# A change to a kernel

A Trainium2 kernel in raw Bass. Each change is traced through the code before it is run; then its result is given, and at the end why.

## The inputs

From the reference program:

~~~python
kernel_name = 'mk_vit_tower_d2_tok_img768_r4_172b73'
~~~

The reference program's inputs, by name, type and shape:

~~~text
x: float32 [128, 3, 64, 64]
L0_tok_ln_gamma: float32 [3840]
L0_tok_ln_beta: float32 [3840]
L0_tok_W: float32 [192, 3840]
L0_tok_b: float32 [192]
L0_attn_w_qkv: float32 [576, 192]
L0_attn_b_qkv: float32 [576]
L0_attn_w_proj: float32 [192, 192]
L0_attn_b_proj: float32 [192]
L0_ffn_gate_w: float32 [192, 4]
L0_ffn_gate_b: float32 [4]
L0_ffn_gate_center: float32 [4]
L0_ffn_w1: float32 [4, 192, 768]
L0_ffn_b1: float32 [4, 768]
L0_ffn_w2: float32 [4, 768, 192]
L0_ffn_b2: float32 [4, 192]
L1_attn_w_key: float32 [512, 192]
L1_attn_w_value: float32 [512, 192]
L1_attn_w_query: float32 [512, 192]
L1_attn_w_gate: float32 [8, 192]
L1_attn_w_out: float32 [192, 512]
L1_ffn_w_fc: float32 [192, 6144]
L1_ffn_w_proj: float32 [6144, 192]
L1_ffn_w_gate: float32 [192, 8]
~~~

## The kernel

This version passes the check below. Parts that the changes do not touch are left out, as marked.

~~~python
from contextlib import ExitStack
import concourse.bass as bass
from concourse import mybir
F32 = mybir.dt.float32
BF16 = mybir.dt.bfloat16
I32 = mybir.dt.int32
I16 = mybir.dt.int16
U32 = mybir.dt.uint32
ALU = mybir.AluOpType
ACT = mybir.ActivationFunctionType
AX = mybir.AxisListType
IMGS, CH, SIDE = 128, 3, 64
PATCH = 16
GRID = SIDE // PATCH
NTOK = GRID * GRID
TOKS = IMGS * NTOK
DIM = 192
BLK = 8
NB = SIDE // BLK
BFEAT = CH * BLK * BLK
NCHUNK = 2 * 4 * CH
HEADS, HD = 12, 16
K1 = DIM - 128
ROUND = 12582912.0
BIASES = 8
LN_EPS = 1e-5
FQ_EPS = 1.1920929e-07
BANK_HEADS = [[0, 1, 8, 9], [2, 3, 10, 11], [4, 5], [6, 7]]
HEAD_AT = [0, 4, 8, 10]
SLOT_OF = {h: HEAD_AT[r] + s for r in range(4) for s, h in enumerate(BANK_HEADS[r])}
E0, E1 = 4, 8
HID = 768
HCH = HID // 128
UPW = HID + HID // 2
# ... lines 35 to 37 left out
C_ID, C_TRI, C_ONE = 0, 128, 256
C_PA, C_PB, C_KE, C_KO = 384, 385, 386, 387
C_DEC, C_SEL = 388, 404
C_IOTA = 420
C_TILE = 428
C_P = 468
C_IOTA128 = 471
C_SEG = C_IOTA128 + 128
C_END = C_SEG + E0 * 16 + E1 * 32
COLS = (-1, 1, 0, 2)
TRIPLES = [(P, b) for b in COLS for P in range(2)]
def inner(b):
    return b in (0, 1)
def w_chunk(P, b):
    return 12 * P + 3 * (b + 1)
def build(nc, x_strips, x_blocks, tok_w, tok_w_un, tok_gb, tok_b, consts, qkv_w, qkv_b, proj_w, proj_b,
          gate0_w, gate0_b, ffn0_a, ffn0_b, ffn0_2, ffn0_b2, lin_q, lin_kT, lin_vT, lin_oT, lin_gT,
          gate1_w, ffn1_a, ffn1_b, ffn1_2, rows0, rows1, made0, made1, out):
    with ExitStack() as ctx:
        def sb(name, shape, dt=F32):
            return ctx.enter_context(nc.sbuf_tensor(name, shape, dt))
        sems = {}
        def sem(name):
            if name not in sems:
                sems[name] = ctx.enter_context(nc.semaphore(name))
            return sems[name]
        cst = sb("cst", [128, C_END])
        h = sb("h", [128, NTOK, DIM])
# ... lines 66 to 69 left out
        stat = sb("stat", [128, 512])
        def view(off, shape, dt=F32, parts=slice(0, 128)):
            words = 1
            for n in shape:
# ... lines 74 to 83 left out
            if len(shape) == 4:
                v = v.rearrange("p (a b c d) -> p a b c d", a=shape[0], b=shape[1], c=shape[2])
            return v
        ident = cst[:, C_ID:C_ID + 128]
        ones = cst[:, C_ONE:C_ONE + 128]
        mask_a, mask_b = cst[:, C_PA:C_PA + 1], cst[:, C_PB:C_PB + 1]
        mask_ke, mask_ko = cst[:, C_KE:C_KE + 1], cst[:, C_KO:C_KO + 1]
        at = 0
# ... lines 92 to 94 left out
        wg = view(at, [NCHUNK, DIM]); at += NCHUNK * DIM
        blkbuf = view(at, [4, 4, BFEAT]); at += 16 * BFEAT
        sum_g = view(at, [6, DIM]); at += 6 * DIM
        sum_b = view(at, [6, DIM]); at += 6 * DIM
        prod = view(at, [6, DIM]); at += 6 * DIM
        grid = view(at, [10, 10, 6]); at += 600
        gb = view(at, [60]); at += 60
        assert at <= 33024
        tok_bc = sb("tok_bc", [128, 2, DIM])
        tok_b_row = sb("tok_b_row", [1, DIM])
        wnat = sb("wnat", [128, 7, DIM])
        wT0 = sb("wT0", [128, 576])
        wT1 = sb("wT1", [K1 + 1, 576])
        wp_bf = sb("wp_bf", [96, 2, DIM], BF16)
        wpT0 = sb("wpT0", [128, DIM], BF16)
        wpT1 = sb("wpT1", [K1, DIM], BF16)
        proj_b_row = sb("proj_b_row", [1, DIM])
        wrow = sb("wrow", [96, 2, 2, 128])
        low = sb("low", [128, 5, DIM])
        identb_sb = sb("identb", [128, 128], BF16)
        pbc = sb("pbc", [128, 2, DIM])
        f0_at = 21504
        F1 = dict(n=1, E=E1, sel=2, tiles=TILES1, rows=K1, w1a=ffn1_a, w1b=ffn1_b, w2=view(0, [E1 * HCH * DIM]),
                  seg=C_SEG + E0 * 16, src=rows1, made=made1)
        F0 = dict(n=0, E=E0, sel=1, tiles=TILES0, rows=K1 + 1, w1a=ffn0_a, w1b=ffn0_b, w2=view(f0_at, [E0 * HCH * DIM]),
                  seg=C_SEG, src=rows0, made=made0)
        b2_all = view(f0_at + E0 * HCH * DIM, [E0 * DIM])
        up_at = f0_at + E0 * HCH * DIM + E0 * DIM
        w_up = view(up_at, [4, UPW])
        assert up_at + 4 * UPW <= 33024
        b1_rows = sb("b1_rows", [E0 * HCH, 128])
        b1_all = sb("b1_all", [128, E0 * HCH])
        gate_w0 = [sb("gate0_w0", [128, E0]), sb("gate1_w0", [128, E1])]
        gate_w1 = [sb("gate0_w1", [K1 + 1, E0]), sb("gate1_w1", [K1, E1])]
        gate_c = sb("gate_c", [K1 + 1, E0])
        rt = sb("rt", [128, 1664])
        from_i = sb("from_i", [128, 40], I32)
# ... lines 132 to 142 left out
        at = E1 * HCH * DIM
# ... lines 144 to 158 left out
        PT = view(at, [TOKS]); at += TOKS
        ltmp = view(at, [64]); at += 64
        assert at <= f0_at
        def steps_of(eng, tiles, step):
            turns = (tiles - 8) // 4
            for k in range(4):
                step(k, k, 0)
            with eng.Fori(1, 1 + turns) as j:
                for u in range(4):
                    step(4 * j + u, u, j)
            for k in range(4 + 4 * turns, tiles):
                step(k, k % 4, k // 4)
        def in_tile(F):
            per = 16 * F["sel"]
            return xT1[:, 512:512 + per * F["tiles"]].bitcast(BF16).rearrange("p (c a k) -> p c a k", c=per, a=2)
        def at_least(eng, s, value):
            if not isinstance(value, int) or value > 0:
                eng.wait_ge(s, value)
        kk0 = view(0, [64, 64]); kk1 = view(4096, [64, 64])
        q0 = view(8192, [TOKS]); q1 = view(10240, [TOKS])
        S = view(12288, [16, HEADS * 16])
# ... lines 180 to 191 left out
        ps = ctx.enter_context(nc.psum_tensor("ps", [128, 8, 512], F32))
        half_ps = [ps[:, b:b + 3, :].rearrange("p a b -> p (a b)") for b in (0, 5)]
        block = ctx.enter_context(nc.Block())
        def tok_ps(t):
            i, j = t // GRID, t % GRID
            return ps[:, 2 * i + j // 2, DIM * (j % 2):DIM * (j % 2) + DIM]
        @block.sync
        def _(sp):
            def weights_in(b):
                if inner(b):
                    sp.dma_start(w_un[:, 3 * b:3 * b + 3, :], tok_w_un[:, 3 * b:3 * b + 3, :]).then_inc(sem(f"w_in{b}"), 16)
                for P in range(2):
                    k = w_chunk(P, b)
                    sp.dma_start(w_sh[:, k:k + 3, :], tok_w[:, k:k + 3, :]).then_inc(sem(f"w_in{b}"), 16)
            def blocks_in(start, end):
                for m in range(start, end):
                    if m >= 4:
                        sp.wait_ge(sem("blk_read"), m - 3)
                    sp.dma_start(blkbuf[:, m % 4], x_blocks[:, 4 * m:4 * m + 4, :]).then_inc(sem(f"blk_in{m % 4}"), 16)
# ... lines 211 to 225 left out
            for tile, part, row, n in ((0, 0, 0, 128), (1, 0, 192, 128), (2, 0, 128, 64), (2, 64, 320, 64),
                                       (3, 0, 384, 128), (4, 0, 512, 64)):
                sp.dma_start(wnat[part:part + n, tile, :], qkv_w[row:row + n, :]).then_inc(sem("wnat_in"), 16)
                col = 128 * tile + part
                sp.dma_start(wT1[K1:K1 + 1, col:col + n], qkv_b[:, row:row + n]).then_inc(sem("bias_in"), 16)
            for c in range(2):
                sp.dma_start(wnat[0:96, 5 + c, :], proj_w[96 * c:96 * c + 96, :]).then_inc(sem("wnat_in"), 16)
            sp.dma_start(proj_b_row[:], proj_b).then_inc(sem("bias_in"), 16)
            sp.dma_start(b1_rows[:], ffn0_b[K1:K1 + 1, :].rearrange("o (a b) -> (o a) b", b=128)).then_inc(sem("bias_in"), 16)
# ... lines 235 to 239 left out
            def rows_out(F):
                for i in range(4):
                    sp.wait_ge(sem("xn_ready"), 4 * (1 + 2 * F["n"]) + i + 1)
                    sp.dma_start(F["src"].rearrange("(b t) c -> b t c", t=NTOK)[:, 4 * i:4 * i + 4, :],
                                 xn[:, 4 * i:4 * i + 4, :]).then_inc(sem(f"rows_out{F['n']}"), 16)
            def up_weights(F):
                n = F["n"]
                sp.wait_ge(sem(f"tiles_ready{n}"), 1)
                for k in range(F["tiles"]):
                    if k >= 4:
                        sp.wait_ge(sem(f"a_ps{n}"), 2 * (k - 3))
                    e = sp.value_load(te_i[0:1, 0, k:k + 1], min_val=0, max_val=HID * (F["E"] - 1))
                    sp.dma_start(w_up[:, k % 4, 0:HID], F["w1a"][:, bass.ds(e, HID)]).then_inc(sem(f"up_in{n}{k % 4}"), 16)
                    for half in range(2):
                        sp.dma_start(w_up[64 * half:64 * half + 64, k % 4, HID:UPW],
                                     F["w1b"][0:K1, bass.ds(e + half * (HID // 2), HID // 2)]).then_inc(sem(f"up_in{n}{k % 4}"), 16)
            def outputs_in(F):
                n = F["n"]
                for u in range(4):
                    sp.wait_ge(sem(f"y_st{n}{u}"), 16 * ((F["tiles"] + 3 - u) // 4))
                for s in range(F["sel"]):
                    made = F["made"][TOKS * s:TOKS * s + TOKS, :].rearrange("(b t) c -> b t c", t=NTOK)
                    for i in range(4):
                        sp.dma_start(got[s][:, 4 * i:4 * i + 4, :], made[:, 4 * i:4 * i + 4, :]).then_inc(sem(f"back{n}_{4 * s + i}"), 16)
            sp.wait_ge(sem("wTr_ready"), 4)
            sp.dma_start(F0["w2"], ffn0_2).then_inc(sem("ffn_in0"), 16)
            sp.dma_start(b2_all, ffn0_b2.to_broadcast([128, E0 * DIM])).then_inc(sem("b2_in"), 16)
            rows_out(F0)
            up_weights(F0)
# ... lines 269 to 272 left out
                             (wvT1[0:K1], lin_vT[128:DIM]), (woT, lin_oT), (wgT0, lin_gT[0:128]), (wgT1[0:K1], lin_gT[128:DIM])):
                sp.dma_start(dst, src).then_inc(sem("lin_in"), 16)
            outputs_in(F0)
            rows_out(F1)
            up_weights(F1)
            outputs_in(F1)
            sp.wait_ge(sem("h_final"), 1)
            sp.dma_start(out, h[:]).then_inc(sem("out_done"), 16)
            sp.wait_ge(sem("out_done"), 16)
        @block.gpsimd
        def _(pool):
            steps = [0]
            def link(ins):
                steps[0] += 1
                ins.then_inc(sem("pool_step"), 1)
                pool.wait_ge(sem("pool_step"), steps[0])
            pool.memset(xT1[K1:K1 + 1, :], 1.0).then_inc(sem("ones_row"), 1)
            pool.wait_ge(sem("ones_row"), 1)
            pool.memset(wnat[64:128, 4, :], 0.0).then_inc(sem("wnat_set"), 1)
            pool.wait_ge(sem("wnat_set"), 1)
            link(pool.memset(grid, 0.0))
            pool.memset(grid[:, :, :, 0:6:3], float(BFEAT // 2)).then_inc(sem("grid_set"), 1)
            pool.wait_ge(sem("grid_set"), 1)
            pool.wait_ge(sem("gb_in"), 16)
            for b in COLS:
                pool.wait_ge(sem(f"w_in{b}"), 48 if inner(b) else 32)
            pool.wait_ge(sem("wg_scaled"), len(TRIPLES))
            pool.wait_ge(sem("wg_added"), 4)
            for n, (P, b) in enumerate(TRIPLES):
                k = w_chunk(P, b)
                half = slice(3 * P, 3 * P + 3)
                beta = gb[:, 30 + k:33 + k].unsqueeze(2).to_broadcast([128, 3, DIM])
                link(pool.tensor_tensor((prod if n > 1 else sum_b)[:, half], w_sh[:, k:k + 3, :], beta, ALU.mult))
                if n > 1:
                    link(pool.tensor_tensor(sum_b[:, half], sum_b[:, half], prod[:, half], ALU.add))
                if n > 1:
                    link(pool.tensor_tensor(sum_g[:, half], sum_g[:, half], wg[:, k:k + 3, :], ALU.add))
                else:
                    link(pool.tensor_copy(sum_g[:, half], wg[:, k:k + 3, :]))
            beta = gb[:, 54:60].unsqueeze(2).to_broadcast([128, 6, DIM])
            link(pool.tensor_tensor(prod, w_un, beta, ALU.mult))
            link(pool.tensor_tensor(sum_b, sum_b, prod, ALU.add))
# ... lines 315 to 318 left out
            def exchange(F):
                n, N = F["n"], F["tiles"]
                def load(k):
                    pool.indirect_dma_start(sx[:, k % 4], None, F["src"],
                                            bass.IndirectOffsetOnAxis(from_i[:, k:k + 1], 0)).then_inc(sem(f"sx_in{n}{k % 4}"), 16)
# ... lines 324 to 341 left out
        def _(act):
# ... lines 343 to 356 left out
            def transposed(stage):
                for i in range(4):
                    act.wait_ge(sem("xT_ps"), 4 * stage + i + 1)
                    act.activation(xT0[:].rearrange("p (b t) -> p b t", t=NTOK)[:, :, 4 * i:4 * i + 4],
                                   ps[:, 2 * (i % 2), :].rearrange("p (j b) -> p b j", j=4),
                                   ACT.Copy).then_inc(sem("xT0_ready"), 1)
            transposed(0)
            def queries(tb):
                cols = slice(512 * tb, 512 * tb + 512)
                n = 3 * tb
                act.wait_ge(sem("qkv_ps"), n + 1)
                act.activation(q0[:, cols], ps[:, 4 + n % 4, :], ACT.Copy).then_inc(sem("qk_act"), 1)
                n += 2
                act.wait_ge(sem("qkv_ps"), n + 1)
                act.activation(q1[0:64, cols], ps[0:64, 4 + n % 4, :], ACT.Copy).then_inc(sem("qk_act"), 1)
            def values(start, end):
                for n in range(12 + start, 12 + end):
                    act.wait_ge(sem("qkv_ps"), n + 1)
                    act.activation(v_sb[:, 2 * (n - 12):2 * (n - 12) + 2, :],
                                   ps[:, 4 + n % 4, 0:2 * DIM].rearrange("p (a b) -> p a b", a=2),
                                   ACT.Copy, scale=0.5).then_inc(sem("v_act"), 1)
            def scores(g):
                act.wait_ge(sem("s_ps"), g + 1)
                for r in range(4):
                    w = 16 * len(BANK_HEADS[r])
                    ins = act.activation(S[:, 4 * g:4 * g + 4, 16 * HEAD_AT[r]:16 * HEAD_AT[r] + w],
                                         ps[:, r, 0:4 * w].rearrange("p (t c) -> p t c", t=4), ACT.Copy, scale=mask_a)
                ins.then_inc(sem("s_act"), 1)
# ... lines 385 to 399 left out
            def powers(part):
                act.wait_ge(sem("q_ready"), part + 1)
                act.activation(half_ps[part].bitcast(I32), qf[:, 1536 * part:1536 * part + 1536], ACT.Copy,
                               scale=-8388608.0, bias=157.0 * 8388608.0).then_inc(sem("power_ready"), 1)
            def guess(part):
                act.wait_ge(sem("exp_int"), part + 1)
                act.activation(half_ps[part], Em[:, 1536 * part:1536 * part + 1536], ACT.Ln, scale=2.0 ** -30).then_inc(sem("ln_out"), 1)
                act.wait_ge(sem("ln_out"), part + 1)
                act.activation(half_ps[part], half_ps[part], ACT.Exp, scale=-1.0).then_inc(sem("guess"), 1)
# ... lines 409 to 462 left out
        def _(pe):
            def transposes(stage, i, banks):
                pe.wait_ge(sem("xn_ready"), 4 * stage + i + 1)
                if i >= 2:
                    pe.wait_ge(sem("xT0_ready"), 4 * stage + i - 1)
                    pe.wait_ge(sem("xT1_ready"), 4 * stage + i - 1)
                for j in range(4):
                    pe.transpose(ps[:, 2 * (i % 2), 128 * j:128 * j + 128], xn[:, 4 * i + j, 0:128], ident)
                for j in range(4):
                    mm = pe.transpose(ps[0:K1, 2 * (i % 2) + 1, 128 * j:128 * j + 128], xn[:, 4 * i + j, 128:DIM], ident)
                mm.then_inc(sem("xT_ps"), 1)
            def spread(n, bank):
                pe.wait_ge(sem("mm_ready"), n + 1)
                pe.transpose(ps[0:2, bank + 1, 384:512], stat[:, 0:2], ident).then_inc(sem("mmT_ps"), 1)
                pe.wait_ge(sem("mm_diag"), n + 1)
                pe.matmul(ps[:, bank, 384:386], ones[0:2, :], stat[0:2, 4:6], start=True, stop=True).then_inc(sem("mm_ps"), 1)
            opened, left = set(), {}
            for P in range(2):
# ... lines 481 to 484 left out
            def part(i, j, P, b, c):
                strip = i + P
                rows = slice(64, 128) if strip == 0 else slice(0, 64) if strip == GRID else slice(0, 128)
                t, bank = 4 * i + j, 2 * i + j // 2
                left[t] -= 1
                mm = pe.matmul(tok_ps(t), xs[rows, strip % GRID, 2 * j + b, 128 * c:128 * c + 128], wg[rows, w_chunk(P, b) + c, :],
                               start=bank not in opened, stop=left[t] == 0, skip_group_check=True)
                opened.add(bank)
                return mm
            def columns(b):
                return [(c, j) for c in range(CH) for j in range(GRID) if 0 <= 2 * j + b < NB]
# ... lines 496 to 505 left out
            for i, P in ((0, 1), (1, 0), (1, 1), (2, 0), (2, 1), (3, 0)):
# ... lines 507 to 510 left out
                for b in COLS:
                    if (i, P, b) == (1, 1, 0):
# ... lines 513 to 516 left out
                        pe.matmul(ps[:, 5, 0:DIM], ones, sum_b[:, 0, :], start=True, stop=False)
                        pe.matmul(ps[:, 5, 0:DIM], ones[0:1, :], tok_b_row[:], start=False, stop=True).then_inc(sem("tok_bc_ps"), 1)
                    if (i, P, b) == (3, 0, 2):
                        pe.wait_ge(sem("tok_out"), 8)
                        pe.wait_ge(sem("wfq_ready"), 1)
                        for c, kw in ((0, slice(0, 128)), (1, slice(128, DIM))):
                            for t in range(5):
# ... lines 524 to 537 left out
            pe.wait_ge(sem("ones_row"), 1)
            pe.wait_ge(sem("tok_out"), 16)
            def bank_free(m):
                if m < 12:
                    pe.wait_ge(sem("qk_act"), sum(x % 3 != 1 for x in range(m + 1)))
                    if m:
                        pe.wait_ge(sem("k_dve"), sum(x % 3 != 0 for x in range(m + 1)))
                else:
                    pe.wait_ge(sem("v_act"), m - 11)
            def qk(tb):
                for mt in range(3):
                    n = 3 * tb + mt
                    if n >= 4:
                        bank_free(n - 4)
                    cols = slice(512 * tb, 512 * tb + 512)
                    pe.matmul(ps[:, 4 + n % 4, :], wT0[:, 128 * mt:128 * mt + 128], xT0[:, cols], start=True, stop=False)
                    pe.matmul(ps[:, 4 + n % 4, :], wT1[:, 128 * mt:128 * mt + 128], xT1[0:K1 + 1, cols], start=False,
                              stop=True).then_inc(sem("qkv_ps"), 1)
            def values(start, end):
                for n in range(12 + start, 12 + end):
                    bank_free(n - 4)
                    for u in range(2):
                        cols = slice(128 * (2 * (n - 12) + u), 128 * (2 * (n - 12) + u) + 128)
                        o = ps[:, 4 + n % 4, DIM * u:DIM * u + DIM]
                        pe.matmul(o, xT0[:, cols], wT0[:, 384:576], start=True, stop=False)
                        mm = pe.matmul(o, xT1[0:K1 + 1, cols], wT1[:, 384:576], start=False, stop=True)
                    mm.then_inc(sem("qkv_ps"), 1)
            def scores(g):
                pe.wait_ge(sem("qk_act"), 2 * g + 2)
                pe.wait_ge(sem("k_dve"), 2 * g + 2)
                if g:
                    pe.wait_ge(sem("s_dve"), g)
                for tl in range(4):
                    for j in range(4):
                        col = 128 * (4 * g + tl) + 32 * j
                        for chunk in range(2):
                            for r in range(4 if chunk == 0 else 2):
                                rows = slice(32 * r, 32 * r + 32)
                                nh = len(BANK_HEADS[r])
                                o = ps[32 * j:32 * j + 32, r, 0:128 * nh].rearrange(
                                    "p (a t s m) -> p a t s m", a=2, t=4, s=nh)[:, :, tl, 2 * chunk:2 * chunk + 2, :]
                                mm = pe.matmul(o.rearrange("p a s m -> p s a m"), (q1 if chunk else q0)[rows, col:col + 32],
                                               (kk1 if chunk else kk0)[rows, col // 32, :].rearrange("p (s a m) -> p s a m", s=2, a=2),
                                               start=True, stop=True, skip_group_check=True)
                mm.then_inc(sem("s_ps"), 1)
# ... lines 583 to 595 left out
            for tq in range(4):
                pe.wait_ge(sem("wTr_ready"), tq + 1)
                for tt in range(4):
                    T = 4 * tq + tt
# ... lines 600 to 606 left out
            spread(1, 6)
            pe.wait_ge(sem("wproj_ready"), 1)
            pe.wait_ge(sem("aq_ready"), 1)
            pe.wait_ge(sem("aq_act"), 1)
# ... lines 611 to 619 left out
            pe.transpose(ps[:, 5, 256:256 + E0 * HCH], b1_rows[:], ident[0:E0 * HCH, 0:E0 * HCH])
            pe.matmul(ps[:, 5, 0:DIM], ones[0:1, :], proj_b_row[:], start=True, stop=True).then_inc(sem("wp_ps"), 1)
            for tq in range(4):
                for j in range(4):
# ... lines 624 to 638 left out
            def router(F):
# ... lines 640 to 645 left out
                def logits(i):
                    pe.wait_ge(sem("xT0_ready"), 4 * (1 + 2 * n) + i + 1)
                    pe.wait_ge(sem("xT1_ready"), 4 * (1 + 2 * n) + i + 1)
                    for t in range(4 * i, 4 * i + 4):
                        pe.matmul(ps[:, 4, E * t:E * t + E], x0[:, :, t], gate_w0[n][:], start=True, stop=False)
                        mm = pe.matmul(ps[:, 4, E * t:E * t + E], x1[:, :, t], gate_w1[n][:], start=False, stop=True)
                    return mm
# ... lines 653 to 661 left out
                pe.matmul(ps[:, 5, 0:cols], cst[:, C_TRI:C_TRI + 128], oh, start=True, stop=True)
                pe.matmul(ps[:, 6, 0:cols], ones, oh, start=True, stop=True).then_inc(sem("rank_ps"), 1)
                pe.wait_ge(sem(f"hot{n}"), 1)
                for c in range(16 * F["sel"]):
                    mm = pe.matmul(ps[:, 7, 0:2 * F["tiles"]], place[:, c, :], in_tile(F)[:, c].rearrange("p a k -> p (a k)"),
                                   start=(c == 0), stop=(c == 16 * F["sel"] - 1))
# ... lines 668 to 670 left out
                def turn(k, u, fourth_k):
                    pe.wait_ge(sem(f"sx_in{n}{u}"), 16 * fourth_k + 16)
                    at_least(pe, sem(f"x_out{n}"), k)
                    pe.transpose(ps[:, 0, 0:128], sx[:, u, 0:128], ident)
                    pe.transpose(ps[0:K1, 0, 128:256], sx[:, u, 128:DIM], ident).then_inc(sem(f"x_ps{n}"), 1)
# ... lines 676 to 681 left out
                    def o(c):
                        return ps[:, 1 + 2 * u + c // 3, 128 * (c % 3):128 * (c % 3) + 128]
# ... lines 684 to 748 left out
        def _(dve):
            steps = [0]
            def link(ins):
                steps[0] += 1
                ins.then_inc(sem("dve_step"), 1)
                dve.wait_ge(sem("dve_step"), steps[0])
            def rsqrt(y, v, a, b):
                link(dve.tensor_scalar(a.bitcast(U32), v.bitcast(U32), 1, None, ALU.logical_shift_right))
                link(dve.tensor_scalar(y.bitcast(I32), a.bitcast(I32), -1.0, float(0x5F3759DF), ALU.mult, ALU.add))
                for _ in range(4):
                    link(dve.scalar_tensor_tensor(a, y, -0.5, y, ALU.mult, ALU.mult))
                    link(dve.tensor_tensor(b, a, v, ALU.mult))
                    link(dve.scalar_tensor_tensor(y, b, 1.5, y, ALU.add, ALU.mult))
            def layer_norm(i, inc):
                st = stat[:, 16:40].rearrange("p (a b) -> p a b", a=4)
                mv = stat[:, 40:48].rearrange("p (a b) -> p a b", a=4)
                for j in range(4):
                    ins = dve.bn_stats(st[:, j], h[:, 4 * i + j, :])
                link(ins)
                for j in range(4):
                    ins = dve.bn_aggr(mv[:, j], st[:, j])
                link(ins)
                ve, a, b, y = (stat[:, 48 + 4 * n:52 + 4 * n] for n in range(4))
                link(dve.tensor_scalar(ve, mv[:, :, 1], LN_EPS, None, ALU.add))
                rsqrt(y, ve, a, b)
                for j in range(4):
                    ins = dve.tensor_scalar(xn[:, 4 * i + j, :], h[:, 4 * i + j, :], mv[:, j, 0:1], y[:, j:j + 1],
                                            ALU.subtract, ALU.mult)
                ins.then_inc(sem(inc), 1)
            st = stat[:, 288:384].rearrange("p (a b) -> p a b", a=NTOK)
            def ln_stats(start, end):
                for t in range(start, end):
                    ins = dve.bn_stats(st[:, t], h[:, t, :])
                return ins
            def layer_norms(ins):
                mv = stat[:, 384:416].rearrange("p (a b) -> p a b", a=NTOK)
# ... lines 785 to 795 left out
            def transposed(stage):
                for i in range(4):
                    dve.wait_ge(sem("xT_ps"), 4 * stage + i + 1)
                    dve.tensor_copy(xT1[0:K1].rearrange("p (b t) -> p b t", t=NTOK)[:, :, 4 * i:4 * i + 4],
                                    ps[0:K1, 2 * (i % 2) + 1, :].rearrange("p (j b) -> p b j", j=4)
                                    ).then_inc(sem("xT1_ready"), 1)
            dve.wait_ge(sem("gb_in"), 16)
            for n, (P, b) in enumerate(TRIPLES):
                if not inner(b):
                    continue
                dve.wait_ge(sem("wg_scaled"), n + 1)
                rows = slice(64, 128) if P == 0 else slice(0, 64)
                for c in range(CH):
                    k, u = w_chunk(P, b) + c, 3 * b + c
                    ins = dve.scalar_tensor_tensor(wg[rows, k, :], w_un[rows, u, :], gb[rows, 24 + u:25 + u], wg[rows, k, :],
                                                   ALU.mult, ALU.add)
                ins.then_inc(sem("wg_added"), 1)
# ... lines 813 to 821 left out
                    continue
                i = (n - 1) // 2
                dve.wait_ge(sem("blk_read"), m + 1)
                for j in range(4):
                    t = 4 * i + j
                    dve.bn_aggr(m16[:, t, :], grid[:, 2 * i:2 * i + 4, 2 * j:2 * j + 4, :].rearrange("p r c s -> p r (c s)"))
                    ins = dve.bn_aggr(m4[:, t, :], grid[:, 2 * i + 1:2 * i + 3, 2 * j + 1:2 * j + 3, :].rearrange("p r c s -> p r (c s)"))
            link(ins)
            tmv = stat[:, 320:352].rearrange("p (a b) -> p a b", b=2)
            link(dve.tensor_tensor(tmv, m4, m16, ALU.subtract))
            link(dve.scalar_tensor_tensor(m16, tmv, 0.2, m16, ALU.mult, ALU.add))
            link(dve.scalar_tensor_tensor(tmv[:, :, 1], tmv[:, :, 0], 0.16, tmv[:, :, 0], ALU.mult, ALU.mult))
            link(dve.tensor_tensor(m16[:, :, 1], m16[:, :, 1], tmv[:, :, 1], ALU.add))
            tmv = m16
            ve, a, b, y, ny = (stat[:, 136 + 16 * n:152 + 16 * n] for n in range(5))
            link(dve.tensor_scalar(ve, tmv[:, :, 1], LN_EPS, None, ALU.add))
            rsqrt(y, ve, a, b)
            link(dve.scalar_tensor_tensor(ny, tmv[:, :, 0], -1.0, y, ALU.mult, ALU.mult))
            def attention_weights(rows, tiles, set_by):
                count = tiles.stop - tiles.start
                wmx, wmn, wsc, wiv = (stat[rows, 64 + 8 * n + tiles.start:64 + 8 * n + tiles.stop] for n in range(4))
                dve.tensor_reduce(wmx, wnat[rows, tiles, :], AX.X, ALU.max)
                link(dve.tensor_reduce(wmn, wnat[rows, tiles, :], AX.X, ALU.min, negate=True))
                link(dve.tensor_tensor(wsc, wmx, wmn, ALU.max))
                wabs, whi, wer, wlo = wmx, wmn, stat[rows, 232:232 + count], stat[rows, 224:224 + count]
                link(dve.tensor_copy(wabs, wsc))
                link(dve.tensor_scalar(wsc, wsc, 1 / 127.5, None, ALU.mult))
                def scale_error():
                    link(dve.tensor_scalar(whi.bitcast(U32), wsc.bitcast(U32), 0xFFFFF000, None, ALU.bitwise_and))
                    dve.tensor_tensor(wlo, wsc, whi, ALU.subtract)
                    link(dve.scalar_tensor_tensor(wer, whi, 127.5, wabs, ALU.mult, ALU.subtract))
                    link(dve.scalar_tensor_tensor(wer, wlo, 127.5, wer, ALU.mult, ALU.add))
                scale_error()
                link(dve.scalar_tensor_tensor(wsc, wer, -1 / 127.5, wsc, ALU.mult, ALU.add))
                scale_error()
                link(dve.scalar_tensor_tensor(wlo, wabs, 2.0 ** -18 / 127.5, wer, ALU.mult, ALU.is_ge))
                link(dve.tensor_scalar(wlo, wlo, -1.0, -127.0, ALU.mult, ALU.add))
                link(dve.tensor_scalar(wsc, wsc, FQ_EPS, None, ALU.max))
                link(dve.reciprocal(wiv, wsc))
                def each(ap):
                    return ap.unsqueeze(2).to_broadcast([rows.stop, count, DIM])
                w, lw = wnat[rows, tiles, :], low[rows, 0:count, :]
                link(dve.tensor_tensor(w, w, each(wiv), ALU.mult))
                link(dve.tensor_scalar(lw, w, -127.4999, -0.25, ALU.is_le, ALU.mult))
                link(dve.tensor_tensor(w, w, lw, ALU.add))
                link(dve.tensor_scalar(w, w, ROUND, ROUND, ALU.add, ALU.subtract))
                link(dve.tensor_tensor(w, w, each(wlo), ALU.max))
                link(dve.tensor_scalar(w, w, 127.0, None, ALU.min))
                if tiles.start == 0:
                    dve.tensor_tensor(w, w, each(wsc), ALU.mult).then_inc(sem(set_by), 1)
                    return
                dve.tensor_copy(wp_bf[:], w)
                link(dve.tensor_reduce(stat[0:96, 96:98], w, AX.X, ALU.add))
                for c in range(2):
                    link(dve.tensor_scalar(wrow[:, c, 0, :], ones[0:96, :], wsc[:, c:c + 1], None, ALU.mult))
                    link(dve.tensor_scalar(wrow[:, c, 1, :], wrow[:, c, 0, :], stat[0:96, 96 + c:97 + c], None, ALU.mult))
                link(dve.tensor_copy(identb_sb[:], ident))
                dve.memset(stat[:, 10:11], ROUND).then_inc(sem(set_by), 1)
            dve.wait_ge(sem("wnat_set"), 1)
            dve.wait_ge(sem("wnat_in"), 128)
            attention_weights(slice(0, 128), slice(0, 5), "wfq_ready")
            dve.wait_ge(sem("tok_bc_ready"), 1)
            for t in range(NTOK):
                ins = dve.scalar_tensor_tensor(h[:, t, :], tok_bc[:, 0, :], ny[:, t:t + 1], tok_bc[:, 1, :], ALU.mult, ALU.add)
            link(ins)
            dve.wait_ge(sem("gate_in"), 80)
            dve.tensor_tensor(gate_w1[0][K1:K1 + 1, :], gate_w1[0][K1:K1 + 1, :], gate_c[K1:K1 + 1, :],
                              ALU.subtract).then_inc(sem("gate_bias"), 1)
            dve.wait_ge(sem("cst_in"), 16)
            dve.tensor_copy(iota_bf[:], cst[:, C_IOTA128:C_IOTA128 + 128])
            for i in range(4):
                dve.wait_ge(sem("tok_ps"), i + 1)
                for t in range(4 * i, 4 * i + 4):
                    ins = dve.scalar_tensor_tensor(h[:, t, :], tok_ps(t), y[:, t:t + 1], h[:, t, :], ALU.mult, ALU.add)
                    ins.then_inc(sem("tok_out"), 1)
                dve.wait_ge(sem("tok_out"), 4 * i + 4)
                layer_norm(i, "xn_ready")
            transposed(0)
            def keys(tb):
                n = 3 * tb + 1
                pair = slice(16 * tb, 16 * tb + 16)
                dve.wait_ge(sem("qkv_ps"), n + 1)
                src = ps[:, 4 + n % 4, :].rearrange("p (a b) -> p a b", b=32)
                dve.tensor_scalar(kk0[:, pair, 0:32], src, mask_ke, None, ALU.mult)
                dve.tensor_scalar(kk0[:, pair, 32:64], src, mask_ko, None, ALU.mult).then_inc(sem("k_dve"), 1)
                n += 1
                dve.wait_ge(sem("qkv_ps"), n + 1)
                src = ps[64:128, 4 + n % 4, :].rearrange("p (a b) -> p a b", b=32)
                dve.tensor_scalar(kk1[0:64, pair, 0:32], src, mask_ke[64:128], None, ALU.mult)
                dve.tensor_scalar(kk1[0:64, pair, 32:64], src, mask_ko[64:128], None, ALU.mult).then_inc(sem("k_dve"), 1)
            def scores(g):
                dve.wait_ge(sem("s_act"), g + 1)
                for r in range(4):
                    w = 16 * len(BANK_HEADS[r])
                    sv = S[:, 4 * g:4 * g + 4, 16 * HEAD_AT[r]:16 * HEAD_AT[r] + w]
                    ins = dve.scalar_tensor_tensor(
                        sv, ps[:, r, 4 * w:8 * w].rearrange("p (t c) -> p t c", t=4), mask_b, sv, ALU.mult, ALU.add)
                ins.then_inc(sem("s_dve"), 1)
                dve.wait_ge(sem("s_dve"), g + 1)
                dve.tensor_reduce(stat[:, 240 + g:241 + g], S[:, 4 * g:4 * g + 4, :], AX.XY, ALU.max)
                link(dve.tensor_reduce(stat[:, 256 + g:257 + g], S[:, 4 * g:4 * g + 4, :], AX.XY, ALU.min, negate=True))
            keys(0)
            keys(1)
            scores(0)
            keys(2)
            scores(1)
            keys(3)
            attention_weights(slice(0, 96), slice(5, 7), "wproj_ready")
            scores(2)
            scores(3)
            def level_scalars(n, cols, bank):
                dve.tensor_reduce(stat[:, 0:1], stat[:, 240:240 + cols], AX.X, ALU.max)
                dve.tensor_reduce(stat[:, 1:2], stat[:, 256:256 + cols], AX.X, ALU.max).then_inc(sem("mm_ready"), 1)
                dve.wait_ge(sem("mmT_ps"), n + 1)
                link(dve.tensor_reduce(stat[0:2, 2:3], ps[0:2, bank + 1, 384:512], AX.X, ALU.max))
                dve.tensor_scalar(stat[0:2, 4:6], ident[0:2, 0:2], stat[0:2, 2:3], None, ALU.mult).then_inc(sem("mm_diag"), 1)
                dve.wait_ge(sem("mm_ps"), n + 1)
                link(dve.tensor_copy(stat[:, 12:14], ps[:, bank, 384:386]))
                link(dve.tensor_tensor(stat[:, 6:7], stat[:, 12:13], stat[:, 13:14], ALU.add))
                link(dve.tensor_scalar(stat[:, 6:7], stat[:, 6:7], 1 / 15, FQ_EPS, ALU.mult, ALU.max))
                link(dve.reciprocal(stat[:, 7:8], stat[:, 6:7]))
                link(dve.tensor_scalar(stat[:, 8:9], stat[:, 13:14], stat[:, 7:8], ROUND, ALU.mult, ALU.add))
                dve.tensor_scalar(stat[:, 9:10], stat[:, 8:9], 2 * ROUND, None, ALU.subtract).then_inc(sem("scalars"), 1)
                dve.wait_ge(sem("scalars"), n + 1)
            level_scalars(0, 4, 0)
            scale, inv, shift = stat[:, 6:7], stat[:, 7:8], stat[:, 9:10]
# ... lines 948 to 952 left out
            link(dve.tensor_scalar(raw[:, 2:3], stat[:, 285:286], 1.0 / 0.35815147, None, ALU.mult))
            link(dve.tensor_scalar(fl, raw, ROUND, ROUND, ALU.add, ALU.subtract))
            link(dve.tensor_tensor(gt, fl, raw, ALU.is_gt))
            link(dve.tensor_tensor(fl, fl, gt, ALU.subtract))
            link(dve.reciprocal(stat[:, 286:287], fl[:, 0:1]))
            link(dve.tensor_scalar(stat[:, 287:288], fl[:, 0:1], -1.0, None, ALU.mult))
            inv_x0, neg_x0, bb, cc = stat[:, 286:287], stat[:, 287:288], fl[:, 1:2], fl[:, 2:3]
            def flat(ap):
                return ap.rearrange("p a b -> p (a b)")
            def rows(ap):
                return ap.rearrange("p (a b) -> p a b", b=16)
            rmax, rsum = stat[:, 288:480], view(24576, [192])
            part_of = [(slice(1536 * x, 1536 * x + 1536), slice(96 * x, 96 * x + 96)) for x in range(2)]
            def across(ap, part):
                return ap[:, part_of[part][1]].unsqueeze(2).to_broadcast([128, 96, 16])
            def quotients(part):
                c, b = part_of[part]
                link(dve.tensor_reduce(rmax[:, b], rows(lev[:, c]), AX.X, ALU.max))
                link(dve.tensor_scalar(rmax[:, b], rmax[:, b], 15.0, None, ALU.min))
                link(dve.scalar_tensor_tensor(rows(nd[:, c]), rows(lev[:, c]), 15.0, across(rmax, part), ALU.min, ALU.subtract))
                dve.tensor_scalar(qf[:, c], nd[:, c], inv_x0, 0.46875, ALU.mult, ALU.subtract).then_inc(sem("q_ready"), 1)
                dve.wait_ge(sem("q_ready"), part + 1)
            def exponentials(part):
                c, b = part_of[part]
                link(dve.scalar_tensor_tensor(rr[:, c], qf[:, c], neg_x0, nd[:, c], ALU.mult, ALU.add))
                link(dve.scalar_tensor_tensor(rb[:, c], rr[:, c], bb, rr[:, c], ALU.add, ALU.mult))
                dve.wait_ge(sem("power_ready"), part + 1)
                link(dve.scalar_tensor_tensor(Ee[:, c], rb[:, c], cc, half_ps[part], ALU.add, ALU.mult))
                link(dve.tensor_scalar(Ee[:, c], Ee[:, c], 0.0, None, ALU.max))
                dve.tensor_scalar(Em[:, c], Ee[:, c], 1.0, None, ALU.max).then_inc(sem("exp_int"), 1)
                link(dve.tensor_reduce(rsum[:, b], rows(Ee[:, c]), AX.X, ALU.add))
            def weights(part):
                c, b = part_of[part]
                R = rho[:, c]
                dve.wait_ge(sem("exp_int"), part + 1)
                dve.wait_ge(sem("guess"), part + 1)
                link(dve.scalar_tensor_tensor(rb[:, c], Em[:, c], 2.0 ** -30, half_ps[part], ALU.mult, ALU.mult))
                link(dve.scalar_tensor_tensor(R, rb[:, c], 2.0, half_ps[part], ALU.subtract, ALU.mult))
                link(dve.scalar_tensor_tensor(rows(R), rows(R), -2.0 ** -30, across(rsum, part), ALU.mult, ALU.mult))
                link(dve.tensor_scalar(R, R, 8388608.0, 8388608.0, ALU.add, ALU.subtract))
                link(dve.tensor_scalar(R, R, 4 / 3, None, ALU.mult))
                link(dve.tensor_scalar(R.bitcast(U32), R.bitcast(U32), 0x7F800000, 0x7F800000, ALU.bitwise_and, ALU.bitwise_xor))
                dve.scalar_tensor_tensor(Em[:, c], Ee[:, c], 0.0, R, ALU.is_gt, ALU.mult).then_inc(sem("weights"), 1)
            def turned_weights(part):
                for tq in range(2 * part, 2 * part + 2):
                    quarter = slice(48 * tq, 48 * tq + 48)
                    dve.transpose(flat(wTr[:, quarter, :]),
                                  wx[:, quarter].rearrange("p a b c -> p (a b c)")).then_inc(sem("wTr_ready"), 1)
            link(dve.tensor_scalar(flat(S)[:, 0:1536], flat(S)[:, 0:1536], inv, ROUND, ALU.mult, ALU.add))
            link(dve.tensor_scalar(lev[:, 0:1536], flat(S)[:, 0:1536], shift, 0.0, ALU.add, ALU.max))
            quotients(0)
            exponentials(0)
# ... lines 1005 to 1012 left out
            c, b = part_of[1]
            dve.tensor_scalar(wx[:, b, 0, :], rows(Em[:, c]), mask_a, None, ALU.mult)
            link(dve.tensor_scalar(wx[:, b, 1, :], rows(Em[:, c]), mask_b, None, ALU.mult))
            turned_weights(1)
            for half in range(2):
                dve.wait_ge(sem("o_ps"), 2 * half + 2)
                for j in range(4):
                    o = ps[:, 4 * half + j, 0:2 * DIM]
                    dve.tensor_reduce(stat[:, 240 + 4 * half + j:241 + 4 * half + j], o, AX.X, ALU.max)
                    ins = dve.tensor_reduce(stat[:, 256 + 4 * half + j:257 + 4 * half + j], o, AX.X, ALU.min, negate=True)
            link(ins)
            level_scalars(1, 8, 6)
            for b in range(4):
                o = ps[:, b, 0:2 * DIM].rearrange("p (a c) -> p a c", a=2)
                d = o1[:, 8 * (b // 4) + b % 4:8 * (b // 4) + b % 4 + 5:4, :]
                ins = dve.tensor_scalar(d, o, inv, ROUND, ALU.mult, ALU.add)
            link(ins)
            dve.tensor_scalar(flat(aq[:, 0:8]), flat(o1[:, 0:8]), shift, 0.0, ALU.add, ALU.max).then_inc(sem("aq_ready"), 1)
            dve.wait_ge(sem("aq_act"), 1)
            link(dve.tensor_scalar(stat[:, 14:15], shift, ROUND, None, ALU.add))
# ... lines 1033 to 1070 left out
            def choose(oh, p, idx, most, ge, E):
                iota = cst[:, C_IOTA:C_IOTA + E].unsqueeze(1).to_broadcast([128, NTOK, E])
                link(dve.tensor_reduce(most, p, AX.X, ALU.max))
                link(dve.tensor_tensor(ge, p, most.unsqueeze(2).to_broadcast([128, NTOK, E]), ALU.is_ge))
                link(dve.scalar_tensor_tensor(ge, ge, -8.0, iota, ALU.mult, ALU.add))
                link(dve.tensor_reduce(idx, ge, AX.X, ALU.min))
                link(dve.scalar_tensor_tensor(ge, iota, 8.0, idx.unsqueeze(2).to_broadcast([128, NTOK, E]), ALU.subtract, ALU.is_equal))
                link(dve.tensor_copy(oh.rearrange("p e t -> p t e"), ge))
            def route(F):
# ... lines 1080 to 1090 left out
                else:
                    wide = [128, NTOK, E]
                    link(dve.tensor_reduce(a16, lg, AX.X, ALU.max))
                    dve.tensor_tensor(ex, lg, a16.unsqueeze(2).to_broadcast(wide), ALU.subtract).then_inc(sem("soft_in"), 1)
                    dve.wait_ge(sem("soft_exp"), 1)
                    link(dve.tensor_reduce(a16, ex, AX.X, ALU.add))
# ... lines 1097 to 1161 left out
                def turned(k, u):
                    dve.wait_ge(sem(f"x_ps{n}"), k + 1)
                    at_least(dve, sem(f"a_ps{n}"), 2 * k - 2)
                    dve.tensor_copy(sT[:, u, 0:128], ps[:, 0, 0:128])
                    dve.tensor_copy(sT[0:64, u, 128:256], ps[0:64, 0, 128:256])
                    dve.tensor_copy(sT[64:128, u, 128:256], ps[0:64, 0, 128:256]).then_inc(sem(f"x_out{n}"), 1)
# ... lines 1168 to 1199 left out
            dve.tensor_copy(wgx0, wgT0.unsqueeze(2).to_broadcast([128, 8, 16]))
            dve.tensor_copy(wgx1[0:K1], wgT1[0:K1].unsqueeze(2).to_broadcast([K1, 8, 16])).then_inc(sem("lin_set"), 1)
            transposed(2)
            dve.wait_ge(sem("lin_kv"), 1)
# ... lines 1204 to 1209 left out
            link(dve.tensor_tensor(ltmp[:, 0:16], ps[:, 4, 128:144], cst[:, C_SEL:C_SEL + 16], ALU.mult))
            dve.tensor_reduce(stat[:, 500:501], ltmp[:, 0:16], AX.X, ALU.add).then_inc(sem("gate_logit"), 1)
            dve.wait_ge(sem("gate_exp"), 1)
            link(dve.tensor_scalar(stat[:, 502:503], stat[:, 501:502], 1.0, None, ALU.add))
# ... lines 1214 to 1270 left out
    def tok(w):
        n = w.shape[0]
        w = w.reshape(n, 2, BLK, 2, BLK, 5, CH)
        sh = np.empty((128, 2, 4, CH, n), w.dtype)
        un = np.empty((128, 2, CH, n), w.dtype)
        for P in range(2):
            for b in range(-1, 3):
                g = {(0, 0): 1, (1, 1): 2, (0, 1): 3, (1, 0): 4}[P, int(b >= 1)]
                sh[:, P, b + 1] = w[:, :, :, (b + 1) % 2, :, g, :].transpose(1, 2, 3, 4, 0).reshape(128, CH, n)
        for b in range(2):
            un[:, b] = w[:, ::-1, :, b, :, 0, :].transpose(1, 2, 3, 4, 0).reshape(128, CH, n)
        return sh.reshape(128, NCHUNK, n), un.reshape(128, 6, n)
# ... lines 1283 to 1290 left out
    def chunked(w):
        return w.reshape(-1, 128, w.shape[-1]).transpose(1, 0, 2)
# ... lines 1293 to 1307 left out
def kernel(**inputs):
# ... lines 1309 to 1312 left out
    args = {n: nc.dram_tensor(n, a.shape, F32, kind="ExternalInput").ap() for n, a in arrays.items()}
    args["out"] = nc.dram_tensor("out", (IMGS, NTOK, DIM), F32, kind="ExternalOutput").ap()
    for n, tiles in enumerate((TILES0, TILES1)):
        args[f"rows{n}"] = nc.dram_tensor(f"rows{n}", (TOKS, DIM), F32).ap()
        args[f"made{n}"] = nc.dram_tensor(f"made{n}", ((n + 1) * TOKS + 128 * tiles, DIM), F32).ap()
# ... lines 1318 to 1321 left out
~~~

## The check

Each version is built for the chip and then run in the instruction-level simulator with its race detector on. The run must end, and the outputs must be finite and agree with the reference within bounds. A version can fail by a data race, a semaphore race, a deadlock, NaN or inf, wrong values, a read of memory that it has not written, or a refusal by the build. The simulator fills memory that was never written with NaN and refuses most reads of bytes that still belong to an earlier tile. The race detector takes semaphore waits and drains, with what follows from them, as order. Queue order serves between TensorE's matmuls and transposes, except in the row-tile case below; on another engine it does not order a compute instruction's write after an earlier compute instruction's read, whatever the distance. It also counts as data races, when nothing orders them, two engines on one PSUM bank and 32-partition quadrant, reads included; two matmuls from different row tiles of one tiling mode into one bank and quadrant; and two Pool instructions in which different Q7 cores both read or both write the same 16 partitions, the cores being counted from each operand's start partition. A wait on an engine's compute instruction covers its earlier compute instructions. Most reads of SBUF or PSUM bytes last written under another tensor's name are refused, padding included.

## Change 1, to the kernel above

~~~diff
--- before.py
+++ after.py
@@ -110,7 +110,7 @@
         wpT1 = sb("wpT1", [K1, DIM], BF16)
         proj_b_row = sb("proj_b_row", [1, DIM])
         wrow = sb("wrow", [96, 2, 2, 128])
-        low = sb("low", [128, 5, DIM])
+        low = sb("low", [128, 7, DIM])
         identb_sb = sb("identb", [128, 128], BF16)
         pbc = sb("pbc", [128, 2, DIM])
         f0_at = 21504
@@ -288,6 +288,7 @@
                 pool.wait_ge(sem("pool_step"), steps[0])
             pool.memset(xT1[K1:K1 + 1, :], 1.0).then_inc(sem("ones_row"), 1)
             pool.wait_ge(sem("ones_row"), 1)
+            link(pool.memset(wnat[96:128, 5:7, :], 0.0))
             pool.memset(wnat[64:128, 4, :], 0.0).then_inc(sem("wnat_set"), 1)
             pool.wait_ge(sem("wnat_set"), 1)
             link(pool.memset(grid, 0.0))
@@ -837,13 +838,12 @@
             link(dve.tensor_scalar(ve, tmv[:, :, 1], LN_EPS, None, ALU.add))
             rsqrt(y, ve, a, b)
             link(dve.scalar_tensor_tensor(ny, tmv[:, :, 0], -1.0, y, ALU.mult, ALU.mult))
-            def attention_weights(rows, tiles, set_by):
-                count = tiles.stop - tiles.start
-                wmx, wmn, wsc, wiv = (stat[rows, 64 + 8 * n + tiles.start:64 + 8 * n + tiles.stop] for n in range(4))
-                dve.tensor_reduce(wmx, wnat[rows, tiles, :], AX.X, ALU.max)
-                link(dve.tensor_reduce(wmn, wnat[rows, tiles, :], AX.X, ALU.min, negate=True))
+            wmx, wmn, wsc, wiv = (stat[:, 64 + 8 * n:71 + 8 * n] for n in range(4))
+            def attention_weights():
+                dve.tensor_reduce(wmx, wnat[:], AX.X, ALU.max)
+                link(dve.tensor_reduce(wmn, wnat[:], AX.X, ALU.min, negate=True))
                 link(dve.tensor_tensor(wsc, wmx, wmn, ALU.max))
-                wabs, whi, wer, wlo = wmx, wmn, stat[rows, 232:232 + count], stat[rows, 224:224 + count]
+                wabs, whi, wer, wlo = wmx, wmn, stat[:, 232:239], stat[:, 224:231]
                 link(dve.tensor_copy(wabs, wsc))
                 link(dve.tensor_scalar(wsc, wsc, 1 / 127.5, None, ALU.mult))
                 def scale_error():
@@ -859,27 +859,27 @@
                 link(dve.tensor_scalar(wsc, wsc, FQ_EPS, None, ALU.max))
                 link(dve.reciprocal(wiv, wsc))
                 def each(ap):
-                    return ap.unsqueeze(2).to_broadcast([rows.stop, count, DIM])
-                w, lw = wnat[rows, tiles, :], low[rows, 0:count, :]
+                    return ap.unsqueeze(2).to_broadcast([128, 7, DIM])
+                w = wnat[:]
                 link(dve.tensor_tensor(w, w, each(wiv), ALU.mult))
-                link(dve.tensor_scalar(lw, w, -127.4999, -0.25, ALU.is_le, ALU.mult))
-                link(dve.tensor_tensor(w, w, lw, ALU.add))
+                link(dve.tensor_scalar(low[:], w, -127.4999, -0.25, ALU.is_le, ALU.mult))
+                link(dve.tensor_tensor(w, w, low[:], ALU.add))
                 link(dve.tensor_scalar(w, w, ROUND, ROUND, ALU.add, ALU.subtract))
                 link(dve.tensor_tensor(w, w, each(wlo), ALU.max))
                 link(dve.tensor_scalar(w, w, 127.0, None, ALU.min))
-                if tiles.start == 0:
-                    dve.tensor_tensor(w, w, each(wsc), ALU.mult).then_inc(sem(set_by), 1)
-                    return
+                dve.tensor_tensor(w[:, 0:5], w[:, 0:5], each(wsc)[:, 0:5], ALU.mult).then_inc(sem("wfq_ready"), 1)
+            def projection_rows():
+                w = wnat[0:96, 5:7, :]
                 dve.tensor_copy(wp_bf[:], w)
                 link(dve.tensor_reduce(stat[0:96, 96:98], w, AX.X, ALU.add))
                 for c in range(2):
-                    link(dve.tensor_scalar(wrow[:, c, 0, :], ones[0:96, :], wsc[:, c:c + 1], None, ALU.mult))
+                    link(dve.tensor_scalar(wrow[:, c, 0, :], ones[0:96, :], wsc[0:96, 5 + c:6 + c], None, ALU.mult))
                     link(dve.tensor_scalar(wrow[:, c, 1, :], wrow[:, c, 0, :], stat[0:96, 96 + c:97 + c], None, ALU.mult))
                 link(dve.tensor_copy(identb_sb[:], ident))
-                dve.memset(stat[:, 10:11], ROUND).then_inc(sem(set_by), 1)
+                dve.memset(stat[:, 10:11], ROUND).then_inc(sem("wproj_ready"), 1)
             dve.wait_ge(sem("wnat_set"), 1)
             dve.wait_ge(sem("wnat_in"), 128)
-            attention_weights(slice(0, 128), slice(0, 5), "wfq_ready")
+            attention_weights()
             dve.wait_ge(sem("tok_bc_ready"), 1)
             for t in range(NTOK):
                 ins = dve.scalar_tensor_tensor(h[:, t, :], tok_bc[:, 0, :], ny[:, t:t + 1], tok_bc[:, 1, :], ALU.mult, ALU.add)
@@ -896,6 +896,8 @@
                     ins.then_inc(sem("tok_out"), 1)
                 dve.wait_ge(sem("tok_out"), 4 * i + 4)
                 layer_norm(i, "xn_ready")
+                if i == 1:
+                    projection_rows()
             transposed(0)
             def keys(tb):
                 n = 3 * tb + 1
@@ -926,7 +928,6 @@
             keys(2)
             scores(1)
             keys(3)
-            attention_weights(slice(0, 96), slice(5, 7), "wproj_ready")
             scores(2)
             scores(3)
             def level_scalars(n, cols, bank):
~~~

### Trace

1. The hunks in order.
   - `low` grows from [128, 5, DIM] to [128, 7, DIM], which adds 1536 B per partition.
   - Pool gains a linked memset of `wnat[96:128, 5:7, :]`.
   - `attention_weights` loses its arguments and works on all of `wnat[:]`, with `stat` columns 64:71, 72:79, 80:87, 88:95, 224:231 and 232:239.
   - The final scaling covers tiles 0:5 only. A new `projection_rows` writes `wp_bf`, `stat[0:96, 96:98]`, `wrow`, `identb_sb` and `stat[:, 10:11]`, and increments `wproj_ready`.
   - The first call covers all tiles. `projection_rows()` runs at i == 1 in the token loop, and the later call between `keys(3)` and `scores(2)` goes.

2. Space. The printed SBUF tensors, in bytes per partition:
   - `cst` has C_END = 471 + 128 + 64 + 256 = 919 words, or 3676. `h` is 12288 and `stat` 2048.
   - `tok_bc` 1536, `tok_b_row` 768, `wnat` 5376, `wT0` and `wT1` 2304 each.
   - `wp_bf` 768, `wpT0` and `wpT1` 384 each, `proj_b_row` 768, `wrow` 2048, new `low` 5376, `identb` 256, `pbc` 1536.
   - `b1_rows` 512, `b1_all` 96, gates and `gate_c` 112, `rt` 6656, `from_i` 160.
   - These add to 49356. Lines 66 to 69 are left out. If they hold `xn` (12288), `xT0` and `xT1` (8192 each) and an arena of 33024 words (132096), the sum is 210124.
   - The SBUF page of the Trainium skill gives about 208 KiB usable. That leaves about 2,700 B for the names in lines 132 to 142, such as `iota_bf`, whose sizes are not printed. The total cannot be formed. Nothing printed exceeds the limit, and a small risk stays.

3. Who writes each byte of `wnat` before the first reduce? Tiles 0, 1 and 3 get 128 rows by DMA. Tile 2 gets 0:64 and 64:128. Tile 4 gets rows 0:64 by DMA and 64:128 by Pool. Tiles 5 and 6 get rows 0:96 from `wnat[0:96, 5 + c, :]`, and rows 96:128 from the new memset. All bytes are covered under the name `wnat`. The DMA count is 6 + 2 = 8, so `dve.wait_ge(sem("wnat_in"), 128)` needs all eight, both projection loads included.

4. Is the new memset ordered before the DVE read? It is issued before `pool.memset(wnat[64:128, 4, :], 0.0).then_inc(sem("wnat_set"), 1)`, and DVE waits `wnat_set` 1. The `link` itself makes Pool wait on `pool_step` 1 before the next memset. That wait matters for cores too: from start 96 cores 0 and 1 write partitions 96:128, while from start 64 cores 2 and 3 write them. The wait in `link` stands between the two. Before it, the `ones_row` wait closes the neighbour. The link counter is computed, so later thresholds follow. The memset and the DMAs into tiles 5 and 6 meet in no partition, since 96 is the boundary.

5. Zero rows. In rows 96:128 of tiles 5 and 6, wmx = 0 and the negated minimum is a zero, so wsc = 0. Both error passes give 0. The `is_ge` of 0 against 0 gives 1 and wlo = -128. Then `FQ_EPS` lifts wsc, the reciprocal is about 8.4e6, and w = 0 throughout. No NaN arises. Tile 4's padding already took this path.

6. Operands. `each(wsc)[:, 0:5]` is [128, 5, DIM], matching `w[:, 0:5]`. `each(wiv)` is [128, 7, DIM] against `wnat[:]`. The column groups are 7 wide at a pitch of 8, so none overlap. 232:239 stops before 240, where the score maxima start, and 224:231 stops before 232. `ny` ends at 216. The scalar `wsc[0:96, 5 + c:6 + c]` addresses stat column 85 + c, where the old sliced call had put tile 5 + c. All starts are partition 0 for both SBUF inputs.

7. Do the values for the projection agree? In the old call tiles 5:7 went through the same chain up to `min 127.0` and were not multiplied by wsc. Now the last multiply touches 0:5 only, so tiles 5:7 still hold integer levels. `wp_bf`, the row sums and `wrow` therefore receive the old values.

8. Does wsc survive until i == 1? Between the calls DVE writes `h`, `gate_w1`, `iota_bf`, and in `layer_norm` `xn` and stat 16:40, 40:48 and 48:64. Columns 80:87 are not among them. `y` (184:200) and `ny` (200:216) are read by the token steps and are not written by the new groups. Lines 813 to 821 are left out, so the placement of `m16` and `m4` is unseen, but the `h` initialisation reads only `tok_bc` and `ny`, so those statistics are finished by then.

9. Order inside `projection_rows`. `dve.tensor_copy(wp_bf[:], w)` reads tiles 5:7, last written by the linked min. The unlinked multiply with `wfq_ready` writes tiles 0:5 only, so it is disjoint. The reduce is linked before `stat[0:96, 96 + c:97 + c]` is read, and `wrow[:, c, 0, :]` is linked before it feeds `wrow[:, c, 1, :]`. `ones` and `ident` live in `cst`: could they be read too early? `dve.wait_ge(sem("cst_in"), 16)` stands before the token loop, so they have landed.

10. Earlier signalling. `wproj_ready` is still incremented once, on the last instruction, and PE waits for 1 after `spread(1, 6)`. `wp_bf`, `wrow` and `identb_sb` are standalone tensors with no arena alias, so moving the writes forward meets no strip or weight view. Column 10 is not written by `level_scalars`, which uses 0:3, 4:10 and 12:14. `layer_norm` starts at 16. So ROUND persists.

11. Can the move close a cycle? At i == 1 the eight `tok_out` increments have already happened and been waited for, so PE's `pe.wait_ge(sem("tok_out"), 8)` passes. `wfq_ready` was raised before the loop. `projection_rows` waits only on `dve_step`, its own counter. i = 2 then waits `tok_ps` 3 as before. `layer_norm(1)` had raised `xn_ready` already.

12. The removed block between `keys(3)` and `scores(2)`. Its links also ordered earlier DVE work. `keys(3)` writes kk0 and kk1 and signals `k_dve`. `scores(2)` touches S columns 8:12, PSUM banks 0 to 3 and stat 242 and 258. These do not meet. `scores(2)` waits `s_act` 3 first, and its own `s_dve` wait separates the S write from the reduces. The final link of `scores(3)` covers the reduces before `level_scalars` reads 240:244.

13. WAR on `wnat`: PE transposes read tiles 0:5 after `wfq_ready`, and nothing writes `wnat` afterwards now. `low` is written and read once, with a link between.

14. Weighing. The riskiest new access is the full-height read of `wnat[96:128, 5:7]`, closed by the linked Pool memset ahead of `wnat_set`. Next is the long-lived `wsc`, closed by the disjoint stat columns. What remains open is the unformed SBUF total and unseen uses of stat. The forecast is a pass, with a build refusal for space as the first alternative.

Verdict before the run: it passes the check (chance of passing: 83 in 100).

### Result

The version passed the check. It also gave the right result on a Trainium2 chip.

## Why change 1 passed

A near version failed with a data race:

~~~text
RaceCondition: Serialization hazard (Pool instruction with Q7 core 0 writing SBUF partitions 96-111 then Pool instruction with Q7 core 2 writing SBUF partitions 96-111): the earlier instruction is Pool instruction #6 and engine Pool is only synchronized with Pool instructions through #5 when the current instruction issues; two Q7 cores both reading, or both writing, the same 16 SBUF partitions at the same time can corrupt data and hang the Pool engine (seen on trn2 hardware). Make the Pool engine wait for the earlier instruction's completion before it issues the current one.
Earlier instruction:
[cut]
~~~

From that version to this one:

~~~diff
--- before.py
+++ after.py
@@ -289,5 +289,5 @@
             pool.memset(xT1[K1:K1 + 1, :], 1.0).then_inc(sem("ones_row"), 1)
             pool.wait_ge(sem("ones_row"), 1)
-            pool.memset(wnat[96:128, 5:7, :], 0.0)
+            link(pool.memset(wnat[96:128, 5:7, :], 0.0))
             pool.memset(wnat[64:128, 4, :], 0.0).then_inc(sem("wnat_set"), 1)
             pool.wait_ge(sem("wnat_set"), 1)
~~~

The riskiest new line is `link(pool.memset(wnat[96:128, 5:7, :], 0.0))`, followed directly by `pool.memset(wnat[64:128, 4, :], 0.0)`. The two write different tiles, so no byte is shared. Their Q7 cores differ, however. Counted from the operand's start partition, core 0 writes 96-111 in the first memset. In the second, which starts at 64, core 2 writes 96-111.

`link` attaches `pool_step` and makes Pool wait for 1 before the second memset issues. The near version differs only in lacking that `link`. Its message reports exactly such a pair: core 0, then core 2, on partitions 96-111, with the earlier instruction not yet synchronised. The instruction text is cut, but the two versions differ only in this `link`, and the cores and partitions named are those of these two memsets. The deciding rule, two Q7 cores both writing the same 16 partitions, comes from the check and the message. The GPSIMD page of the Trainium skill adds that consecutive Pool instructions are no barrier between cores.

The rest holds too. The memset fills rows 96:128 before `wnat_set`, so the full-height reduces read written bytes. The last multiply covers tiles 0 to 4 only, so `projection_rows` still sees integer levels. `wsc[0:96, 5 + c:6 + c]` is stat column 85 + c, and `layer_norm` writes stat 16:64.

The trace in hindsight. The forecast was right. Step 4 decided it: it named cores 0 and 1 from start 96 against cores 2 and 3 from start 64, and closed the pair with the wait in `link`, which is the hazard the near version's message reports. Step 2 could not form the SBUF total, because lines 66 to 69 and 132 to 142 are left out and the sizes of `xn`, `xT0`, `xT1` and the arena were supposed. The accepted build settles that doubt. Step 8 rested partly on unseen lines 813 to 821, and step 14 left unseen uses of `stat` open. The pass in the simulator and the right result on the chip settle these for this version.

To carry over. When a Pool memset is added beside another whose start partition differs, count the Q7 cores from each start; if different cores write the same 16 partitions, a completion wait or an explicit drain must stand between them even though the bytes are disjoint.
